# A change to a kernel

A Trainium2 kernel in raw Bass. Each change is traced through the code before it is run; then its result is given, and at the end why.

## The inputs

From the reference program:

~~~python
kernel_name = 'mk_flamingo_gated_d1_seqx_r4_c88f54'
~~~

The reference program's inputs, by name, type and shape:

~~~text
x: float32 [32, 112, 256]
ctx_1024: float32 [32, 375, 256]
g_xattn: float32 [1]
g_ffn: float32 [1]
L0_xattn_Wq: float32 [256, 256]
L0_xattn_bq: float32 [256]
L0_xattn_Wk: float32 [256, 256]
L0_xattn_bk: float32 [256]
L0_xattn_Wv: float32 [256, 256]
L0_xattn_bv: float32 [256]
L0_xattn_Wo: float32 [256, 256]
L0_xattn_bo: float32 [256]
L0_xattn_w1: float32 [64, 3]
L0_xattn_b1: float32 [64]
L0_xattn_w2: float32 [64, 64]
L0_xattn_b2: float32 [64]
L0_xattn_w3: float32 [1, 64]
L0_xattn_b3: float32 [1]
L0_ffn_w_gate: float32 [1024, 256]
L0_ffn_w_up: float32 [1024, 256]
L0_ffn_w_down: float32 [256, 1024]
~~~

## The kernel

This version passes the check below. Parts that the changes do not touch are left out, as marked.

~~~python
import math
from contextlib import ExitStack
import concourse.bass as bass
from concourse import mybir
F32 = mybir.dt.float32
BF16 = mybir.dt.bfloat16
ALU = mybir.AluOpType
ACT = mybir.ActivationFunctionType
AX = mybir.AxisListType
B, SQ, SK, D = 32, 112, 375, 256
H, DK = 16, 16
P = 128
C = D // P
HG = P // DK
KC = 3
KR = SK // KC
# ... lines 17 to 24 left out
PARTS = 3
K_STACK = [0, 1, 2, 0, 1, 0]
STACK = len(K_STACK) * DK
# ... lines 28 to 36 stand in the diff
        def sb(name, shape, dt=F32):
            return es.enter_context(nc.sbuf_tensor(name, shape, dt))
        def ps(name, shape, dt=F32):
            return es.enter_context(nc.psum_tensor(name, shape, dt))
        def sem(name):
            return es.enter_context(nc.semaphore(name))
# ... lines 43 to 48 left out
        gx, tg = sb("gx_sb", [P, 1]), sb("tg_sb", [P, 1])
        ident, identb = sb("ident_sb", [P, P]), sb("identb_sb", [P, P], BF16)
        hmask = sb("hmask_sb", [P, HG])
        tgbo = sb("tgbo", [P, D])
        st1, mv = sb("st1", [SQ, B, 6]), sb("mv", [SQ, B, 2])
        rstd, vpe, sdev = sb("rstd", [SQ, B]), sb("vpe", [SQ, B]), sb("sdev", [SQ, B])
        ctxt = sb("ctxt", [P, RING, C, SK])
# ... lines 56 to 65 stand in the diff
        stats = sb("stats", [SQ, RING, H, 6])
        fa, fb, fc, fd = (sb(f"f{i}", [SQ, 2 * H]) for i in "abcd")
        prod, prodm = sb("prod", [P, 2, C]), sb("prodm", [P, 2, HG, C])
        hid1, hid2 = sb("hid1", [DH, 2 * H]), sb("hid2", [DH, 2 * H])
# ... lines 70 to 73 left out
        rl, on, onn, ong = sb("rl", [SQ, H]), sb("on", [SQ, D]), sb("onn", [SQ, D]), sb("ong", [SQ, D])
        ot, xb = sb("ot", [P, C, SQ]), sb("xb", [SQ, D])
        p_s = [ps(f"p_s{i}", [P, 2, 512]) for i in range(2)]
        p_t = [ps(f"p_t{i}", [P, 512]) for i in range(2)]
# ... lines 78 to 84 stand in the diff
        s_prp, s_pra = sem("s_setup_pool"), sem("s_setup_act")
        s_xn, s_xt, s_xtc = sem("s_xn"), sem("s_xt"), sem("s_xt_copied")
# ... lines 87 to 94 stand in the diff
        s_feat, s_fx = sem("s_feats"), sem("s_feat_chain")
        s_h1, s_g1, s_h2, s_g2, s_h3, s_lt, s_ltx, s_c = (sem(f"s_mlp_{i}") for i in ("h1", "g1", "h2", "g2", "h3", "logt", "clip", "c"))
        s_st, s_e2, s_pv, s_oc = sem("s_scores_t"), sem("s_exp2"), sem("s_pv"), sem("s_o_copied")
        s_ob, s_rl, s_on, s_onx, s_ong = (sem(f"s_o_{i}") for i in ("back", "recip", "normed", "guard_chain", "guarded"))
# ... lines 99 to 119 stand in the diff
                return n % 2 == 0 and 2 <= n <= B
# ... lines 121 to 161 stand in the diff
            for dst, name in ((bq, "bq"), (bk, "bk"), (bv, "bv"), (bo, "bo"), (w2t, "w2t"), (w3b, "w3b"),
                              (b1, "b1"), (b2, "b2"), (b3, "b3"), (gx, "gx")):
                sp.dma_start(dst[:, :], cst[name]).then_inc(s_w, 16)
# ... lines 165 to 254 stand in the diff
            def chain(ins):
                steps[0] += 1
# ... lines 257 to 272 left out
            for b in range(B):
                last = nc.vector.bn_aggr(mv[:, b], st1[:, b])
            chain(last)
            chain(nc.vector.tensor_scalar(vpe[:, :], mv[:, :, 1], EPS, None, ALU.add))
# ... lines 277 to 327 stand in the diff
                    nc.vector.scalar_tensor_tensor(out=fb[:, :], in0=fb[:, :], scalar=even * odd / SK, in1=fb[:, :], op0=ALU.mult, op1=ALU.mult).then_inc(s_fx, 1)
                    upto(4)
                    nc.vector.tensor_tensor(prodm[:, :, :, :], prod[:, :, :].unsqueeze(2).to_broadcast([P, 2, HG, C]),
                                            hmask[:, :].unsqueeze(1).unsqueeze(3).to_broadcast([P, 2, HG, C]), ALU.mult)
                    upto(6)
                    nc.vector.tensor_tensor(fc[:, :], fc[:, :], fb[:, :], ALU.add).then_inc(s_fx, 1)
# ... lines 334 to 362 stand in the diff
                                                       bv[0:KR, :].rearrange("k (h d) -> k h d", d=DK), ALU.add)
# ... lines 364 to 417 stand in the diff
                                                    bias=nm[:, ne % RING, h:h + 1])
                    last.then_inc(s_e1, 1)
                r = t - BACK - 1
# ... lines 421 to 585 stand in the diff
        def sb(name, shape, dt=F32):
            return es.enter_context(nc.sbuf_tensor(name, shape, dt))
        def ps(name, shape, dt=F32):
            return es.enter_context(nc.psum_tensor(name, shape, dt))
        def sem(name):
            return es.enter_context(nc.semaphore(name))
# ... lines 592 to 599 left out
        mv, rstd, vpe, sdev = sb("mv2", [SQ, B, 2]), sb("rstd2", [SQ, B]), sb("vpe2", [SQ, B]), sb("sdev2", [SQ, B])
# ... lines 601 to 603 left out
        xn = [sb(f"fxn{i}", [SQ, D]) for i in range(2)]
# ... lines 605 to 617 left out
        s_w = [sem(f"s_f_{i}") for i in ("gate_weights", "up_weights", "down_weights")]
        s_c, s_pre, s_pra, s_prp, s_tot = (sem(f"s_f_{i}") for i in ("constants", "setup_dve", "setup_act", "setup_pool", "wtotals"))
        s_xn, s_xmx, s_xsc, s_xinv, s_xr, s_xq, s_xt, s_xtc = (sem(f"s_f_{i}") for i in (
            "xn", "xmax", "xscale", "xinverse", "xround", "xquant", "xt", "xt_copied"))
        s_g, s_u, s_sg, s_h, s_hmx, s_hsc, s_hinv, s_hr, s_hq = (sem(f"s_f_{i}") for i in (
            "gated", "up", "silu", "h", "hmax", "hscale", "hinverse", "hround", "hquant"))
        s_ht, s_htc, s_y, s_yo = (sem(f"s_f_{i}") for i in ("ht", "ht_copied", "down", "y"))
        s_out = [sem("s_f_out0"), sem("s_f_out1")]
        s_gate = sem("s_ffn_gate")
        XN, XMAX, XROUND, XT, GU, SILU, MUL, HROUND, HT, HTC, DOWN, OUT = 5, 4, 3, 2, 1, 1, 0, -1, -2, -2, -2, -3
# ... lines 628 to 630 left out
        def timeline(engine, slot):
            for s in range(FIRST, FROM):
                slot(s, 0)
            with engine.Fori(0, TURNS2) as j:
                for u in range(2):
                    slot(FROM + u, 2 * j)
            for s in range(FROM + 2 * TURNS2, LAST):
                slot(s, 0)
        block = es.enter_context(nc.Block())
        @block.sync
        def _(sp):
            for i, name in enumerate(("wgt", "wut", "wdt")):
                sp.dma_start(wraw[i][:, :], cst[name].rearrange("(c p) o -> p c o", p=P)).then_inc(s_w[i], 16)
            sp.dma_start(ident[:, :], cst["ident"]).then_inc(s_c, 16)
            sp.dma_start(gf[:, :], cst["gf"]).then_inc(s_c, 16)
            def slot(s, o):
                n = s + OUT
                if 0 <= n < B:
                    out = out_d[n + o]
                    sp.wait_ge(s_yo, n + 1 + o)
                    sp.dma_start(out, yo[n % 2][:, :]).then_inc(s_out[n % 2], 16)
            timeline(sp, slot)
            for i in range(2):
                sp.wait_ge(s_out[i], 16 * (B // 2))
        @block.gpsimd
        def _(pool):
            nc.gpsimd.memset(ones[:, :], 1.0).then_inc(s_prp, 1)
        @block.vector
        def _(dve):
            def chain(ins, value):
                ins.then_inc(s_pre, 1)
                dve.wait_ge(s_pre, value)
# ... lines 663 to 685 left out
            def slot(s, o):
# ... lines 687 to 742 left out
        def _(act):
# ... lines 744 to 750 left out
            def slot(s, o):
                n = s + XROUND
                if 0 <= n < B:
# ... lines 754 to 757 left out
                    nc.scalar.activation(xr[n % 2][:, :], xn[n % 2][:, :], ACT.Copy, scale=xinv[:, bass.ds(n + o, 1)], bias=ROUND).then_inc(s_xr, 1)
                n = s + XN
                if 0 <= n < B:
                    if n >= 2:
                        act.wait_ge(s_xr, n - 1 + o)
                    act.sem_inc(s_gate, 1)
                    nc.scalar.activation(xn[n % 2][:, :], res[:, n + o, :], ACT.Identity, scale=rstd[:, bass.ds(n + o, 1)],
                                         bias=nmr[:, bass.ds(n + o, 1)]).then_inc(s_xn, 1)
                n = s + HROUND
                if 0 <= n < B:
# ... lines 768 to 770 left out
                    act.sem_inc(s_gate, 1)
                    nc.scalar.activation(hr[n % 2][:, :], hh[n % 2][:, :], ACT.Copy, scale=hinv[:, bass.ds(n + o, 1)], bias=ROUND).then_inc(s_hr, 1)
# ... lines 773 to 779 left out
                if 0 <= n < B:
                    act.wait_ge(s_xt, n + 1 + o)
                    if n >= 2:
                        act.wait_ge(s_u, 2 * n - 2 + 2 * o)
                    nc.scalar.copy(xqt[n % 2][:, :, :], p_xt[:, :, :]).then_inc(s_xtc, 1)
                n = s + SILU
                if 0 <= n < B:
                    for hf in range(2):
# ... lines 788 to 790 left out
                        act.sem_inc(s_gate, 1)
# ... lines 792 to 794 left out
        def _(pe):
            pe.wait_ge(s_pre, 5)
            pe.wait_ge(s_prp, 1)
# ... lines 798 to 804 left out
            def slot(s, o):
                n = s + HT
                if 0 <= n < B:
                    pe.wait_ge(s_hq, n + 1 + o)
                    if n > 0:
                        pe.wait_ge(s_htc, n + o)
                    for c in range(FC):
                        last = nc.tensor.transpose(p_ht[:, c, :], hq[n % 2][:, c * P:(c + 1) * P], identb[0:SQ, 0:SQ])
                    last.then_inc(s_ht, 1)
                n = s + XT
                if 0 <= n < B:
                    pe.wait_ge(s_xq, n + 1 + o)
                    if n > 0:
                        pe.wait_ge(s_xtc, n + o)
                    for c in range(C):
                        last = nc.tensor.transpose(p_xt[:, c, :], xq[n % 2][:, c * P:(c + 1) * P], identb[0:SQ, 0:SQ])
                    last.then_inc(s_xt, 1)
                n = s + GU
                if 0 <= n < B:
                    pe.wait_ge(s_xtc, n + 1 + o)
                    if n == 0:
                        pe.wait_ge(s_pre, 13)
                    for hf in range(2):
                        if n > 0:
                            pe.wait_ge(s_sg, 2 * n + hf - 1 + 2 * o)
                        product(p_g[hf], 0, xqt[n % 2], hf).then_inc(s_g, 1)
                    for hf in range(2):
                        if n > 0:
                            pe.wait_ge(s_h, 2 * n + hf - 1 + 2 * o)
                        product(p_u[hf], 1, xqt[n % 2], hf).then_inc(s_u, 1)
                n = s + DOWN
                if 0 <= n < B:
                    pe.wait_ge(s_htc, n + 1 + o)
                    if n == 0:
                        pe.wait_ge(s_pre, 15)
                    if n >= 2:
                        pe.wait_ge(s_yo, n - 1 + o)
                    for k in range(FC):
                        last = nc.tensor.matmul(p_y[n % 2][0:SQ, 0:D], hqt[n % 2][:, k, :], wq8[2][:, k * D:(k + 1) * D], start=(k == 0), stop=(k == FC - 1))
# ... lines 844 to 850 stand in the diff
def kernel(x, ctx_1024, g_xattn, g_ffn, L0_xattn_Wq, L0_xattn_bq, L0_xattn_Wk, L0_xattn_bk, L0_xattn_Wv, L0_xattn_bv,
           L0_xattn_Wo, L0_xattn_bo, L0_xattn_w1, L0_xattn_b1, L0_xattn_w2, L0_xattn_b2, L0_xattn_w3, L0_xattn_b3,
# ... lines 853 to 881 left out
~~~

## The check

Each version is built for the chip and then run in the instruction-level simulator with its race detector on. The run must end, and the outputs must be finite and agree with the reference within bounds. A version can fail by a data race, a semaphore race, a deadlock, NaN or inf, wrong values, a read of memory that it has not written, or a refusal by the build. The simulator fills memory that was never written with NaN and refuses most reads of bytes that still belong to an earlier tile.

## Change 1, to the kernel above

~~~diff
--- before.py
+++ after.py
@@ -28,9 +28,10 @@
 MROW = STACK
 SLOTS = 8
 RING = 4
+KRING = 5
+SRING = 6
+AHEAD = 2
 BACK = 20
-LOOP_FROM = 6
-TURNS = (B - 2 - LOOP_FROM) // RING
 def attention(nc, cst, x_d, ctx_d, qbounce, res, st2):
     es = ExitStack()
     with es:
@@ -56,10 +57,10 @@
         xn, xnt = sb("xn", [SQ, D]), sb("xnt", [P, C, SQ])
         kp, qp = sb("kp", [P, 2, C, PARTS, SK], BF16), sb("qp", [P, 2, PARTS, C, SQ], BF16)
         r1k, r1q = sb("r1k", [P, C, SK]), sb("r1q", [P, C, SQ])
-        kst = [sb(f"kst{i}", [MROW + PARTS, H, SK], BF16) for i in range(RING)]
-        qst = [sb(f"qst{i}", [MROW + PARTS, H, SQ], BF16) for i in range(RING)]
+        kst = [sb(f"kst{i}", [MROW + PARTS, H, SK], BF16) for i in range(KRING)]
+        qst = [sb(f"qst{i}", [MROW + PARTS, H, SQ], BF16) for i in range(KRING)]
         va = [sb(f"va{i}", [KR, KC, H, VW]) for i in range(RING)]
-        sumk, sumq = sb("sumk", [P, RING, C]), sb("sumq", [P, RING, C])
+        sumk, sumq = sb("sumk", [P, SRING, C]), sb("sumq", [P, SRING, C])
         nm = sb("nm", [SQ, RING, H])
         nmp, nmr, nmt = sb("nmp", [SQ, PARTS, H], BF16), sb("nmr", [SQ, H]), sb("nmt", [PARTS * H, SQ], BF16)
         ex = sb("ex", [SQ, 4, SK])
@@ -78,7 +79,6 @@
         RIDE, RIDE_M = KC * SQ, (KC + 1) * SQ
         p_o = ps("p_o", [P, H // 4, SQ])
         p_m = ps("p_m", [P, 512])
-        s_gate = sem("s_gate")
         s_w, s_x, s_k = sem("s_weights"), sem("s_x_loaded"), sem("s_consts")
         s_ctx = [sem(f"s_ctx{i}") for i in range(RING)]
         s_pre = sem("s_setup_dve")
@@ -87,8 +87,8 @@
         s_kmm, s_kp0, s_kr1, s_kp1, s_kp2 = (sem(f"s_k_{i}") for i in ("projected", "part0", "rest1", "part1", "part2"))
         s_qmm, s_qp0, s_qr1, s_qp1, s_qp2 = (sem(f"s_q_{i}") for i in ("projected", "part0", "rest1", "part1", "part2"))
         s_vmm, s_vc = sem("s_v_projected"), sem("s_v_copied")
-        s_kst = [sem(f"s_kstack{i}") for i in range(RING)]
-        s_qst = [sem(f"s_qstack{i}") for i in range(RING)]
+        s_kst = [sem(f"s_kstack{i}") for i in range(KRING)]
+        s_qst = [sem(f"s_qstack{i}") for i in range(KRING)]
         s_qd = sem("s_q_in_dram")
         s_s, s_max, s_e1, s_bn = sem("s_scores"), sem("s_max"), sem("s_exp1"), sem("s_bn")
         s_mp, s_mpx, s_mt, s_mtc, s_mrow = sem("s_m_split"), sem("s_m_chain"), sem("s_m_transposed"), sem("s_m_copied"), sem("s_m_rows")
@@ -99,21 +99,17 @@
         s_ott, s_otc, s_op, s_xb, s_x2 = sem("s_ot"), sem("s_ot_copied"), sem("s_o_projected"), sem("s_xb"), sem("s_x2")
         WEIGHTS = 15
         TGBO = 3
-        def count(per_batch, n_s, j, extra=0):
-            return per_batch * n_s + extra + (RING * per_batch) * j
-        def ring_count(per_use, n_s, j, ring=RING):
-            return per_use * (n_s // ring + 1) + (RING // ring * per_use) * j
-        def pair_count(n_s, j):
-            return n_s // 2 + 2 * j
-        def held(engine, value):
-            return value if isinstance(value, int) else engine.snap(value)
+        def count(per_batch, n, extra=0):
+            return per_batch * n + extra
+        def ring_count(per_use, n, ring):
+            return per_use * (n // ring + 1)
         ORDER = [(0, "K0"), (1, "K1"), (2, "OP"), (3, "H2"), (3, "Q"), (4, "V0"), (5, "V1"), (6, "OB")]
         RIDERS = {0: ["OT"], 1: ["XT", "MT"], 2: ["H1"], 3: ["H3"]}
         def active(piece, n):
             if piece in ("V0", "V1"):
                 return 0 <= n < B
             if piece in ("XT", "K0", "K1", "Q"):
-                return 0 <= n + 1 < B
+                return 0 <= n + AHEAD < B
             if piece == "MT":
                 return 0 <= n - 1 < B
             if piece in ("H1", "H2", "H3"):
@@ -121,41 +117,36 @@
             if piece in ("OT", "OP"):
                 return 0 <= n - 4 < B
             return 0 <= n - 3 < B
-        def emptied(piece, n, j):
-            f, m, m4 = n + 1, n - 3, n - 4
+        def emptied(piece, n):
+            f, m, m4 = n + AHEAD, n - 3, n - 4
             return {
-                "MT": lambda: (s_mtc, count(1, n, j)), "XT": lambda: (s_xtc, count(1, f, j, 1)),
-                "K0": lambda: (s_kr1, count(2, f, j, 1)), "K1": lambda: (s_kr1, count(2, f, j, 2)),
-                "Q": lambda: (s_qr1, count(2, f, j, 2)),
-                "V0": lambda: (s_vc, count(2, n, j, 1)), "V1": lambda: (s_vc, count(2, n, j, 2)),
-                "H1": lambda: (s_g1, pair_count(n, j)), "H2": lambda: (s_g2, pair_count(n, j)),
-                "H3": lambda: (s_lt, pair_count(n, j)),
-                "OB": lambda: (s_on, count(1, m, j, 1)), "OT": lambda: (s_otc, count(1, m4, j, 1)),
-                "OP": lambda: (s_x2, count(1, m4, j, 1)),
+                "MT": lambda: (s_mtc, count(1, n)), "XT": lambda: (s_xtc, count(1, f, 1)),
+                "K0": lambda: (s_kr1, count(2, f, 1)), "K1": lambda: (s_kr1, count(2, f, 2)),
+                "Q": lambda: (s_qr1, count(2, f, 2)),
+                "V0": lambda: (s_vc, count(2, n, 1)), "V1": lambda: (s_vc, count(2, n, 2)),
+                "H1": lambda: (s_g1, n // 2), "H2": lambda: (s_g2, n // 2),
+                "H3": lambda: (s_lt, n // 2),
+                "OB": lambda: (s_on, count(1, m, 1)), "OT": lambda: (s_otc, count(1, m4, 1)),
+                "OP": lambda: (s_x2, count(1, m4, 1)),
             }[piece]()
-        def before(piece, n, j):
+        def before(piece, n):
             names = [q for _, q in ORDER]
             at = names.index(piece)
-            while n >= -1:
+            while n >= -AHEAD:
                 at -= 1
                 if at < 0:
                     n, at = n - 1, len(names) - 1
-                if n >= -1 and active(names[at], n):
-                    return emptied(names[at], n, j)
+                if n >= -AHEAD and active(names[at], n):
+                    return emptied(names[at], n)
             return None
-        def timeline(engine, slot):
-            for t in range(-SLOTS, SLOTS * LOOP_FROM):
-                slot(t, 0)
-            with engine.Fori(0, TURNS) as j:
-                for u in range(SLOTS * RING):
-                    slot(SLOTS * LOOP_FROM + u, j)
-            for t in range(SLOTS * (LOOP_FROM + RING * TURNS), SLOTS * (B + 4)):
-                slot(t, 0)
+        def timeline(slot):
+            for t in range(-SLOTS * AHEAD, SLOTS * (B + 4)):
+                slot(t)
         block = es.enter_context(nc.Block())
         @block.sync
         def _(sp):
             sp.dma_start(res[:, :, :], x_d.rearrange("b s d -> s b d")).then_inc(s_x, 16)
-            for i in range(2):
+            for i in range(3):
                 sp.dma_start(ctxt[:, i], ctx_d[i].rearrange("(c p) k -> p c k", p=P)).then_inc(s_ctx[i], 16)
             for dst, name in ((wq, "wqt"), (wk, "wkt"), (wv, "wvt"), (wo, "wot")):
                 sp.dma_start(dst[:, :, :], cst[name].rearrange("(c p) o -> p c o", p=P)).then_inc(s_w, 16)
@@ -165,90 +156,84 @@
             sp.dma_start(w1b[:, :, :], cst["w1b"]).then_inc(s_w, 16)
             sp.dma_start(ident[:, :], cst["ident"]).then_inc(s_k, 16)
             sp.dma_start(hmask[:, :], cst["hmask"]).then_inc(s_k, 16)
-            def slot(t, j):
+            def slot(t):
                 n, p = divmod(t, SLOTS)
-                f = n + 1
-                if p == 0 and n >= 0 and n + 2 < B:
-                    src = ctx_d[held(sp, n + 2 + RING * j)]
-                    if n >= 2:
-                        sp.wait_ge(s_vmm, count(2, n - 2, j, 2))
-                    sp.dma_start(ctxt[:, (n + 2) % RING], src.rearrange("(c p) k -> p c k", p=P)).then_inc(s_ctx[(n + 2) % RING], 16)
+                f = n + AHEAD
+                if p == 0 and n >= 0 and n + 3 < B:
+                    if n >= 1:
+                        sp.wait_ge(s_vmm, count(2, n - 1, 2))
+                    sp.dma_start(ctxt[:, (n + 3) % RING], ctx_d[n + 3].rearrange("(c p) k -> p c k", p=P)).then_inc(s_ctx[(n + 3) % RING], 16)
                 if p == 1 and 0 <= n - 1 < B:
                     b = n - 1
-                    sp.wait_ge(s_mtc, count(1, b, j, 1))
-                    sp.dma_start(qst[b % RING][MROW:MROW + PARTS], nmt[:, :]).then_inc(s_mrow, 16)
+                    sp.wait_ge(s_mtc, count(1, b, 1))
+                    sp.dma_start(qst[b % KRING][MROW:MROW + PARTS], nmt[:, :]).then_inc(s_mrow, 16)
                 if p == 4 and f < B:
-                    if f >= RING:
-                        sp.wait_ge(s_st, count(2 * SLOTS, f - RING, j, 2 * SLOTS))
-                        sp.sem_inc(s_gate, 1)
-                    sp.wait_ge(s_kp2, count(2, f, j, 2))
+                    if f >= KRING:
+                        sp.wait_ge(s_st, count(2 * SLOTS, f - KRING, 2 * SLOTS))
+                    sp.wait_ge(s_kp2, count(2, f, 2))
                     for i, part in enumerate(K_STACK):
                         for c in range(C):
-                            dst = kst[f % RING][i * DK:(i + 1) * DK].rearrange("d (h c) k -> d h c k", c=C)[:, :, c, :]
-                            sp.dma_start(dst, kp[:, f % 2, c, part, :]).then_inc(s_kst[f % RING], 16)
-                    sp.wait_ge(s_qp2, count(1, f, j, 1))
-                    sp.dma_start(qbounce[f % RING].rearrange("r (p c) q -> p r (c q)", c=C),
+                            dst = kst[f % KRING][i * DK:(i + 1) * DK].rearrange("d (h c) k -> d h c k", c=C)[:, :, c, :]
+                            sp.dma_start(dst, kp[:, f % 2, c, part, :]).then_inc(s_kst[f % KRING], 16)
+                    sp.wait_ge(s_qp2, count(1, f, 1))
+                    sp.dma_start(qbounce[f % KRING].rearrange("r (p c) q -> p r (c q)", c=C),
                                  qp[:, f % 2].rearrange("p r c q -> p r (c q)")).then_inc(s_qd, 16)
-                    sp.wait_ge(s_qd, count(16, f, j, 16))
+                    sp.wait_ge(s_qd, count(16, f, 16))
                     for row, first in ((0, 0), (3, 1), (5, 2)):
-                        src = qbounce[f % RING][first:PARTS].rearrange("r (d h) q -> (r d) (h q)", d=DK)
-                        dst = qst[f % RING][row * DK:(row + PARTS - first) * DK].rearrange("p h q -> p (h q)")
-                        sp.dma_start(dst, src).then_inc(s_qst[f % RING], 16)
-            timeline(sp, slot)
+                        src = qbounce[f % KRING][first:PARTS].rearrange("r (d h) q -> (r d) (h q)", d=DK)
+                        dst = qst[f % KRING][row * DK:(row + PARTS - first) * DK].rearrange("p h q -> p (h q)")
+                        sp.dma_start(dst, src).then_inc(s_qst[f % KRING], 16)
+            timeline(slot)
         @block.gpsimd
         def _(pool):
             for i in range(RING):
                 nc.gpsimd.memset(va[i][:, :, :, DK:VW], 1.0).then_inc(s_prp, 1)
-                pool.wait_ge(s_prp, 2 * i + 1)
+                pool.wait_ge(s_prp, i + 1)
+            for i in range(KRING):
                 nc.gpsimd.memset(kst[i][MROW:MROW + PARTS, :, :], 1.0).then_inc(s_prp, 1)
-                pool.wait_ge(s_prp, 2 * i + 2)
-            def slot(t, j):
+                pool.wait_ge(s_prp, RING + i + 1)
+            def slot(t):
                 n, p = divmod(t, SLOTS)
-                f, m = n + 1, n - 3
+                f, m = n + AHEAD, n - 3
                 if p == 0 and 0 <= n - 1 < B:
                     b = n - 1
                     src = nm[:, b % RING, :]
-                    pool.wait_ge(s_max, count(SLOTS, b, j, SLOTS))
+                    pool.wait_ge(s_max, count(SLOTS, b, SLOTS))
                     if b > 0:
-                        pool.wait_ge(s_mt, count(1, b, j))
-                    pool.sem_inc(s_gate, 1)
+                        pool.wait_ge(s_mt, count(1, b))
                     nc.gpsimd.tensor_scalar(nmp[:, 0], src, 1.0, 0.0, ALU.mult, ALU.add).then_inc(s_mpx, 1)
-                    pool.wait_ge(s_mpx, count(3, b, j, 1))
+                    pool.wait_ge(s_mpx, count(3, b, 1))
                     nc.gpsimd.tensor_tensor(nmr[:, :], src, nmp[:, 0], ALU.subtract).then_inc(s_mpx, 1)
-                    pool.wait_ge(s_mpx, count(3, b, j, 2))
-                    pool.sem_inc(s_gate, 1)
+                    pool.wait_ge(s_mpx, count(3, b, 2))
                     nc.gpsimd.tensor_scalar(nmp[:, 1], nmr[:, :], 1.0, 0.0, ALU.mult, ALU.add).then_inc(s_mpx, 1)
-                    pool.wait_ge(s_mpx, count(3, b, j, 3))
+                    pool.wait_ge(s_mpx, count(3, b, 3))
                     nc.gpsimd.tensor_tensor(nmp[:, 2], nmr[:, :], nmp[:, 1], ALU.subtract).then_inc(s_mp, 1)
                 if p in (0, 1) and f < B:
                     c = p
-                    pool.wait_ge(s_kr1, count(2, f, j, c + 1))
-                    pool.sem_inc(s_gate, 1)
+                    pool.wait_ge(s_kr1, count(2, f, c + 1))
                     nc.gpsimd.tensor_scalar(kp[:, f % 2, c, 1], r1k[:, c], 1.0, 0.0, ALU.mult, ALU.add).then_inc(s_kp1, 1)
-                    pool.wait_ge(s_kp1, count(2, f, j, c + 1))
+                    pool.wait_ge(s_kp1, count(2, f, c + 1))
                     nc.gpsimd.tensor_tensor(kp[:, f % 2, c, 2], r1k[:, c], kp[:, f % 2, c, 1], ALU.subtract).then_inc(s_kp2, 1)
                 if p == 3 and f < B:
-                    pool.wait_ge(s_qr1, count(2, f, j, 2))
-                    pool.sem_inc(s_gate, 1)
+                    pool.wait_ge(s_qr1, count(2, f, 2))
                     nc.gpsimd.tensor_scalar(qp[:, f % 2, 1], r1q[:, :, :], 1.0, 0.0, ALU.mult, ALU.add).then_inc(s_qp1, 1)
-                    pool.wait_ge(s_qp1, count(1, f, j, 1))
+                    pool.wait_ge(s_qp1, count(1, f, 1))
                     nc.gpsimd.tensor_tensor(qp[:, f % 2, 0], r1q[:, :, :], qp[:, f % 2, 1], ALU.subtract).then_inc(s_qp2, 1)
                 if p == 6 and 0 <= m < B:
                     if m == 0:
                         pool.wait_ge(s_x, 16)
                         pool.wait_ge(s_pre, TGBO)
                     if m > 0:
-                        pool.wait_ge(s_x2, count(1, m, j))
-                    nc.gpsimd.tensor_tensor(xb[:, :], res[:, m + RING * j, :], tgbo[0:SQ, :], ALU.add).then_inc(s_xb, 1)
-                    pool.wait_ge(s_on, count(1, m, j, 1))
-                    pool.sem_inc(s_gate, 1)
+                        pool.wait_ge(s_x2, count(1, m))
+                    nc.gpsimd.tensor_tensor(xb[:, :], res[:, m, :], tgbo[0:SQ, :], ALU.add).then_inc(s_xb, 1)
+                    pool.wait_ge(s_on, count(1, m, 1))
                     nc.gpsimd.tensor_scalar(onn[:, :], on[:, :], 0.0, -FLT_MAX, ALU.min, ALU.max).then_inc(s_onx, 1)
                     nc.gpsimd.tensor_scalar(on[:, :], on[:, :], FLT_MAX, 0.0, ALU.min, ALU.max).then_inc(s_onx, 1)
                     if m > 0:
-                        pool.wait_ge(s_ott, count(1, m, j))
-                    pool.wait_ge(s_onx, count(2, m, j, 2))
+                        pool.wait_ge(s_ott, count(1, m))
+                    pool.wait_ge(s_onx, count(2, m, 2))
                     nc.gpsimd.tensor_tensor(ong[:, :], onn[:, :], on[:, :], ALU.add).then_inc(s_ong, 1)
-            timeline(pool, slot)
+            timeline(slot)
         @block.vector
         def _(dve):
             steps = [0]
@@ -277,51 +262,51 @@
             dve.wait_ge(s_pra, 2)
             chain(nc.vector.reciprocal(rstd[:, :], sdev[:, :]))
             odd, even = float(SK // 2), float(SK - SK // 2)
-            def slot(t, j):
+            def slot(t):
                 n, p = divmod(t, SLOTS)
-                f, m, m4 = n + 1, n - 3, n - 4
+                f, m, m4 = n + AHEAD, n - 3, n - 4
                 if p == 0 and f < B:
                     if f > 0:
-                        dve.wait_ge(s_xt, count(1, f, j))
-                    nc.vector.tensor_scalar(xn[:, :], res[:, f + RING * j, :], mv[:, f + RING * j, 0:1], rstd[:, bass.ds(f + RING * j, 1)],
+                        dve.wait_ge(s_xt, count(1, f))
+                    nc.vector.tensor_scalar(xn[:, :], res[:, f, :], mv[:, f, 0:1], rstd[:, f:f + 1],
                                             ALU.subtract, ALU.mult).then_inc(s_xn, 1)
                 if p == 4 and n % 2 == 0 and 2 <= n <= B:
-                    dve.wait_ge(s_lt, pair_count(n, j))
+                    dve.wait_ge(s_lt, n // 2)
                     nc.vector.tensor_scalar(lt1[:, :], lt[:, :], LOG_T_MIN, LOG_T_MAX, ALU.max, ALU.min).then_inc(s_ltx, 1)
-                    dve.wait_ge(s_ltx, 3 * (n // 2) - 1 + 6 * j)
+                    dve.wait_ge(s_ltx, 3 * (n // 2) - 1)
                     if n > 2:
-                        dve.wait_ge(s_c, pair_count(n, j) - 1)
+                        dve.wait_ge(s_c, n // 2 - 1)
                     nc.vector.tensor_scalar(lt2[:, :], lt1[:, :], -math.log(2.0), None, ALU.add).then_inc(s_ltx, 1)
                 if 0 <= t - 2 < SLOTS * B:
                     nb, pb = divmod(t - 2, SLOTS)
-                    dve.wait_ge(s_e1, count(SLOTS, nb, j, pb + 1))
+                    dve.wait_ge(s_e1, count(SLOTS, nb, pb + 1))
                     for i in range(2):
                         last = nc.vector.bn_stats(stats[:, nb % RING, 2 * pb + i], ex[:, 2 * (t % 2) + i, :])
                     last.then_inc(s_bn, 1)
                 if 0 <= t < SLOTS * B:
-                    dve.wait_ge(s_s, count(SLOTS, n, j, p + 1))
+                    dve.wait_ge(s_s, count(SLOTS, n, p + 1))
                     nc.vector.tensor_reduce(nm[:, n % RING, 2 * p:2 * p + 2], p_s[t % 2][0:SQ, :, 0:SK], axis=AX.X, op=ALU.max,
                                             negate=True).then_inc(s_max, 1)
                 if p in (0, 1) and f < B:
                     c = p
-                    dve.wait_ge(s_kp0, count(2, f, j, c + 1))
+                    dve.wait_ge(s_kp0, count(2, f, c + 1))
                     if f > 0:
-                        dve.wait_ge(s_kp2, count(2, f - 1, j, c + 1))
+                        dve.wait_ge(s_kp2, count(2, f - 1, c + 1))
                     nc.vector.scalar_tensor_tensor(out=r1k[:, c], in0=p_m[:, 0:SK], scalar=bk[:, c:c + 1], in1=kp[:, f % 2, c, 0],
                                                    op0=ALU.add, op1=ALU.subtract).then_inc(s_kr1, 1)
                 if p == 1 and n % 2 == 0 and 2 <= n <= B:
-                    r0 = (n - 2) % RING
+                    r0, t0 = (n - 2) % RING, (n - 2) % SRING
                     sv = stats[:, r0:r0 + 2].rearrange("q b h s -> q (b h) s")
                     me, ve, mo, vo = sv[:, :, 1], sv[:, :, 2], sv[:, :, 4], sv[:, :, 5]
                     def upto(i):
-                        dve.wait_ge(s_fx, 7 * (n // 2 - 1) + i + (7 * 2) * j)
-                    dve.wait_ge(s_bn, count(SLOTS, n, j))
+                        dve.wait_ge(s_fx, 7 * (n // 2 - 1) + i)
+                    dve.wait_ge(s_bn, count(SLOTS, n))
                     if n > 2:
-                        dve.wait_ge(s_h1, pair_count(n, j) - 1)
+                        dve.wait_ge(s_h1, n // 2 - 1)
                     nc.vector.scalar_tensor_tensor(out=fa[:, :], in0=me, scalar=even / odd, in1=mo, op0=ALU.mult, op1=ALU.add).then_inc(s_fx, 1)
                     nc.vector.tensor_tensor(fb[:, :], me, mo, ALU.subtract).then_inc(s_fx, 1)
                     nc.vector.tensor_tensor(fc[:, :], ve, vo, ALU.add).then_inc(s_fx, 1)
-                    nc.vector.tensor_tensor(prod[:, :, :], sumq[:, r0:r0 + 2, :], sumk[:, r0:r0 + 2, :], ALU.mult).then_inc(s_fx, 1)
+                    nc.vector.tensor_tensor(prod[:, :, :], sumq[:, t0:t0 + 2, :], sumk[:, t0:t0 + 2, :], ALU.mult).then_inc(s_fx, 1)
                     upto(1)
                     nc.vector.reciprocal(fa[:, :], fa[:, :]).then_inc(s_fx, 1)
                     upto(2)
@@ -334,29 +319,29 @@
                     upto(5)
                     nc.vector.tensor_tensor(fd[:, :], fa[:, :], fa[:, :], ALU.mult).then_inc(s_ltx, 1)
                     upto(7)
-                    dve.wait_ge(s_ltx, 3 * (n // 2) - 2 + 6 * j)
+                    dve.wait_ge(s_ltx, 3 * (n // 2) - 2)
                     nc.vector.tensor_tensor(fd[:, :], fd[:, :], fc[:, :], ALU.mult).then_inc(s_feat, 1)
                 if p == 2 and 0 <= m4 < B:
-                    dve.wait_ge(s_op, count(1, m4, j, 1))
-                    dve.wait_ge(s_xb, count(1, m4, j, 1))
-                    nc.vector.scalar_tensor_tensor(out=res[:, m4 + RING * j, :], in0=p_m[0:SQ, 0:D], scalar=tg[0:SQ, 0:1], in1=xb[:, :],
+                    dve.wait_ge(s_op, count(1, m4, 1))
+                    dve.wait_ge(s_xb, count(1, m4, 1))
+                    nc.vector.scalar_tensor_tensor(out=res[:, m4, :], in0=p_m[0:SQ, 0:D], scalar=tg[0:SQ, 0:1], in1=xb[:, :],
                                                    op0=ALU.mult, op1=ALU.add).then_inc(s_x2, 1)
                 if p == 3 and 0 <= m4 < B:
-                    dve.wait_ge(s_x2, count(1, m4, j, 1))
-                    nc.vector.bn_stats(st2[:, m4 + RING * j, :], res[:, m4 + RING * j, :])
+                    dve.wait_ge(s_x2, count(1, m4, 1))
+                    nc.vector.bn_stats(st2[:, m4, :], res[:, m4, :])
                 if p == 3 and f < B:
-                    dve.wait_ge(s_qp0, count(2, f, j, 2))
+                    dve.wait_ge(s_qp0, count(2, f, 2))
                     if f > 0:
-                        dve.wait_ge(s_qp2, count(1, f, j))
+                        dve.wait_ge(s_qp2, count(1, f))
                     for c in range(C):
                         nc.vector.scalar_tensor_tensor(out=r1q[:, c], in0=p_m[:, c * SQ:(c + 1) * SQ], scalar=bq[:, c:c + 1], in1=qp[:, f % 2, 2, c],
                                                        op0=ALU.add, op1=ALU.subtract).then_inc(s_qr1, 1)
                 if p in (4, 5) and 0 <= n < B:
                     if p == 4 and n == 0:
-                        dve.wait_ge(s_prp, 2 * RING)
+                        dve.wait_ge(s_prp, RING + KRING)
                     if p == 4 and n >= RING:
-                        dve.wait_ge(s_pv, count(4, n - RING, j, 4))
-                    dve.wait_ge(s_vmm, count(2, n, j, p - 3))
+                        dve.wait_ge(s_pv, count(4, n - RING, 4))
+                    dve.wait_ge(s_vmm, count(2, n, p - 3))
                     for ch in ((0, 1) if p == 4 else (2,)):
                         last = nc.vector.tensor_tensor(va[n % RING][:, ch, :, 0:DK],
                                                        p_m[0:KR, (ch % 2) * D:(ch % 2 + 1) * D].rearrange("k (h d) -> k h d", d=DK),
@@ -364,54 +349,54 @@
                     last.then_inc(s_vc, 1)
                 if p == 6 and 0 <= m < B:
                     ob = p_m[0:SQ, 0:H * VW].rearrange("q (h v) -> q h v", v=VW)
-                    dve.wait_ge(s_ob, count(1, m, j, 1))
+                    dve.wait_ge(s_ob, count(1, m, 1))
                     nc.vector.reciprocal(rl[:, :], ob[:, :, DK]).then_inc(s_rl, 1)
-                    dve.wait_ge(s_rl, count(1, m, j, 1))
+                    dve.wait_ge(s_rl, count(1, m, 1))
                     if m > 0:
-                        dve.wait_ge(s_ong, count(1, m, j))
+                        dve.wait_ge(s_ong, count(1, m))
                     nc.vector.tensor_tensor(on[:, :].rearrange("q (h d) -> q h d", d=DK), ob[:, :, 0:DK],
                                             rl[:, :].unsqueeze(2).to_broadcast([SQ, H, DK]), ALU.mult).then_inc(s_on, 1)
-            timeline(dve, slot)
+            timeline(slot)
         @block.scalar
         def _(act):
             act.wait_ge(s_w, 16 * WEIGHTS)
             nc.scalar.activation(tg[:, :], gx[:, :], ACT.Tanh).then_inc(s_pra, 1)
             act.wait_ge(s_pre, 10)
             nc.scalar.activation(sdev[:, :], vpe[:, :], ACT.Sqrt).then_inc(s_pra, 1)
-            def slot(t, j):
+            def slot(t):
                 n, p = divmod(t, SLOTS)
-                f, m, m4 = n + 1, n - 3, n - 4
+                f, m, m4 = n + AHEAD, n - 3, n - 4
                 pair = n % 2 == 0 and 2 <= n <= B
                 if p == 1 and 0 <= m4 < B:
-                    act.wait_ge(s_ott, count(1, m4, j, 1))
+                    act.wait_ge(s_ott, count(1, m4, 1))
                     if m4 > 0:
-                        act.wait_ge(s_op, count(1, m4, j))
+                        act.wait_ge(s_op, count(1, m4))
                     for c in range(C):
                         last = nc.scalar.copy(ot[:, c, :], p_t[c][:, RIDE:RIDE + SQ])
                     last.then_inc(s_otc, 1)
                 if p == 2 and 0 <= n - 1 < B:
                     b = n - 1
-                    act.wait_ge(s_mt, count(1, b, j, 1))
+                    act.wait_ge(s_mt, count(1, b, 1))
                     if b > 0:
-                        act.wait_ge(s_mrow, count(16, b, j))
+                        act.wait_ge(s_mrow, count(16, b))
                     nc.scalar.copy(nmt[:, :], p_t[0].ap().bitcast(BF16)[0:PARTS * H, 2 * RIDE_M:2 * RIDE_M + SQ]).then_inc(s_mtc, 1)
                 if p == 2 and f < B:
-                    act.wait_ge(s_xt, count(1, f, j, 1))
+                    act.wait_ge(s_xt, count(1, f, 1))
                     if f > 0:
-                        act.wait_ge(s_qmm, count(1, f, j))
+                        act.wait_ge(s_qmm, count(1, f))
                     for c in range(C):
                         last = nc.scalar.copy(xnt[:, c, :], p_t[c][:, RIDE:RIDE + SQ])
                     last.then_inc(s_xtc, 1)
                 if p == 3 and pair:
-                    act.wait_ge(s_h2, pair_count(n, j))
+                    act.wait_ge(s_h2, n // 2)
                     if n > 2:
-                        act.wait_ge(s_h3, pair_count(n, j) - 1)
+                        act.wait_ge(s_h3, n // 2 - 1)
                     nc.scalar.activation(hid2[:, :], p_m[0:DH, 0:2 * H], ACT.Gelu, bias=b2[:, 0:1]).then_inc(s_g2, 1)
                 if 0 <= t - 1 < SLOTS * B:
                     ne, pe_ = divmod(t - 1, SLOTS)
-                    act.wait_ge(s_max, count(SLOTS, ne, j, pe_ + 1))
+                    act.wait_ge(s_max, count(SLOTS, ne, pe_ + 1))
                     if t - 1 >= 2:
-                        act.wait_ge(s_bn, count(SLOTS, ne, j, pe_ - 1))
+                        act.wait_ge(s_bn, count(SLOTS, ne, pe_ - 1))
                     for i in range(2):
                         h = 2 * pe_ + i
                         last = nc.scalar.activation(ex[:, 2 * ((t - 1) % 2) + i, :], p_s[(t - 1) % 2][0:SQ, i, 0:SK], ACT.Exp,
@@ -421,165 +406,163 @@
                 if 0 <= r < SLOTS * B:
                     nr, pr = divmod(r, SLOTS)
                     if r % 2 == 0 and r >= 4:
-                        act.wait_ge(s_pv, count(4, nr, j, pr // 2 - 1))
+                        act.wait_ge(s_pv, count(4, nr, pr // 2 - 1))
                     for i in range(2):
                         h = 2 * pr + i
-                        act.wait_ge(s_st, count(2 * SLOTS, nr, j, h + 1))
+                        act.wait_ge(s_st, count(2 * SLOTS, nr, h + 1))
                         if h == 0 and nr % 2 == 0:
-                            act.wait_ge(s_c, nr // 2 + 1 + 2 * j)
+                            act.wait_ge(s_c, nr // 2 + 1)
                         nc.scalar.activation(pt[:, (2 * r + i) % 8], p_t[i][0:KR, 0:RIDE].rearrange("k (c q) -> k c q", c=KC), ACT.Exp,
                                              scale=ct[0:KR, nr % RING, h:h + 1]).then_inc(s_e2, 1)
                 if p == 2 and pair:
-                    act.wait_ge(s_h1, pair_count(n, j))
+                    act.wait_ge(s_h1, n // 2)
                     if n > 2:
-                        act.wait_ge(s_h2, pair_count(n, j) - 1)
+                        act.wait_ge(s_h2, n // 2 - 1)
                     nc.scalar.activation(hid1[:, :], p_t[0][0:DH, RIDE:RIDE + 2 * H], ACT.Gelu, bias=b1[:, 0:1]).then_inc(s_g1, 1)
                 if p == 3 and pair:
-                    act.wait_ge(s_h3, pair_count(n, j))
+                    act.wait_ge(s_h3, n // 2)
                     nc.scalar.activation(lt[:, :], p_t[0][:, RIDE:RIDE + 2 * H], ACT.Identity, bias=b3[:, 0:1]).then_inc(s_lt, 1)
                 if p == 4 and pair:
-                    act.wait_ge(s_ltx, 3 * (n // 2) + 6 * j)
+                    act.wait_ge(s_ltx, 3 * (n // 2))
                     r0 = (n - 2) % RING
                     nc.scalar.activation(ct[:, r0:r0 + 2].rearrange("p b h -> p (b h)"), lt2[:, :], ACT.Exp, scale=-1.0).then_inc(s_c, 1)
                 if p in (0, 1) and f < B:
                     c = p
-                    act.wait_ge(s_kmm, count(2, f, j, c + 1))
+                    act.wait_ge(s_kmm, count(2, f, c + 1))
                     if f >= 2 and c == 0:
-                        act.wait_ge(s_kst[(f - 2) % RING], ring_count(192, f - 2, j))
+                        act.wait_ge(s_kst[(f - 2) % KRING], ring_count(192, f - 2, KRING))
                     nc.scalar.activation(kp[:, f % 2, c, 0], p_m[:, 0:SK], ACT.Identity, bias=bk[:, c:c + 1],
-                                         accum_out=sumk[:, f % RING, c:c + 1]).then_inc(s_kp0, 1)
+                                         accum_out=sumk[:, f % SRING, c:c + 1]).then_inc(s_kp0, 1)
                 if p == 3 and f < B:
-                    act.wait_ge(s_qmm, count(1, f, j, 1))
+                    act.wait_ge(s_qmm, count(1, f, 1))
                     if f >= 2:
-                        act.wait_ge(s_qd, count(16, f - 2, j, 16))
+                        act.wait_ge(s_qd, count(16, f - 2, 16))
                     for c in range(C):
                         nc.scalar.activation(qp[:, f % 2, 2, c], p_m[:, c * SQ:(c + 1) * SQ], ACT.Identity, bias=bq[:, c:c + 1],
-                                             accum_out=sumq[:, f % RING, c:c + 1]).then_inc(s_qp0, 1)
+                                             accum_out=sumq[:, f % SRING, c:c + 1]).then_inc(s_qp0, 1)
                 if p == 5 and 0 <= m < B:
-                    act.wait_ge(s_pv, count(4, m, j, 4))
+                    act.wait_ge(s_pv, count(4, m, 4))
                     if m > 0:
-                        act.wait_ge(s_ob, count(1, m, j))
+                        act.wait_ge(s_ob, count(1, m))
                     nc.scalar.copy(oa[:, :, :], p_o[:, :, :]).then_inc(s_oc, 1)
-            timeline(act, slot)
+            timeline(slot)
         @block.tensor
         def _(pe):
             pe.wait_ge(s_pre, 11)
-            def take(piece, n, j):
-                free = before(piece, n, j)
+            def take(piece, n):
+                free = before(piece, n)
                 if free is not None:
                     pe.wait_ge(*free)
-            def slot(t, j):
+            def slot(t):
                 n, p = divmod(t, SLOTS)
-                f, m, m4 = n + 1, n - 3, n - 4
+                f, m, m4 = n + AHEAD, n - 3, n - 4
                 mm = nc.tensor.matmul
                 if p == 3 and active("H2", n):
-                    take("H2", n, j)
-                    pe.wait_ge(s_g1, pair_count(n, j))
-                    pe.sem_inc(s_gate, 1)
+                    take("H2", n)
+                    pe.wait_ge(s_g1, n // 2)
                     mm(p_m[0:DH, 0:2 * H], w2t[:, :], hid1[:, :], start=True, stop=True).then_inc(s_h2, 1)
                 if 0 <= t < SLOTS * B:
                     if p == 0:
-                        pe.wait_ge(s_kst[n % RING], ring_count(192, n, j))
-                        pe.wait_ge(s_qst[n % RING], ring_count(48, n, j))
+                        pe.wait_ge(s_kst[n % KRING], ring_count(192, n, KRING))
+                        pe.wait_ge(s_qst[n % KRING], ring_count(48, n, KRING))
                     if t >= 2:
-                        pe.wait_ge(s_e1, count(SLOTS, n, j, p - 1))
+                        pe.wait_ge(s_e1, count(SLOTS, n, p - 1))
                     for i in range(2):
                         h = 2 * p + i
-                        last = mm(p_s[t % 2][0:SQ, i, 0:SK], qst[n % RING][0:STACK, h, :], kst[n % RING][0:STACK, h, :], start=True, stop=True)
+                        last = mm(p_s[t % 2][0:SQ, i, 0:SK], qst[n % KRING][0:STACK, h, :], kst[n % KRING][0:STACK, h, :], start=True, stop=True)
                     last.then_inc(s_s, 1)
                 if p in (0, 1) and f < B:
                     c = p
-                    take(f"K{c}", n, j)
+                    take(f"K{c}", n)
                     if c == 0:
-                        pe.wait_ge(s_ctx[f % RING], ring_count(16, f, j))
+                        pe.wait_ge(s_ctx[f % RING], ring_count(16, f, RING))
                     for k in range(C):
                         last = mm(p_m[:, 0:SK], wk[:, k, c * P:(c + 1) * P], ctxt[:, f % RING, k, :], start=(k == 0), stop=(k == C - 1))
                     last.then_inc(s_kmm, 1)
                 if p == 2 and active("OP", n):
-                    take("OP", n, j)
-                    pe.wait_ge(s_otc, count(1, m4, j, 1))
+                    take("OP", n)
+                    pe.wait_ge(s_otc, count(1, m4, 1))
                     for k in range(C):
                         last = mm(p_m[0:SQ, 0:D], ot[:, k, :], wo[:, k, :], start=(k == 0), stop=(k == C - 1))
                     last.then_inc(s_op, 1)
                 if p == 3 and f < B:
-                    take("Q", n, j)
-                    pe.wait_ge(s_xtc, count(1, f, j, 1))
+                    take("Q", n)
+                    pe.wait_ge(s_xtc, count(1, f, 1))
                     for c in range(C):
                         for k in range(C):
                             last = mm(p_m[:, c * SQ:(c + 1) * SQ], wq[:, k, c * P:(c + 1) * P], xnt[:, k, :], start=(k == 0), stop=(k == C - 1))
                     last.then_inc(s_qmm, 1)
                 if p in (4, 5) and 0 <= n < B:
-                    take(f"V{p - 4}", n, j)
+                    take(f"V{p - 4}", n)
                     for ch in ((0, 1) if p == 4 else (2,)):
                         for k in range(C):
                             last = mm(p_m[0:KR, (ch % 2) * D:(ch % 2 + 1) * D], ctxt[:, n % RING, k, ch * KR:(ch + 1) * KR], wv[:, k, :],
                                       start=(k == 0), stop=(k == C - 1))
                     last.then_inc(s_vmm, 1)
                 if p == 6 and active("OB", n):
-                    take("OB", n, j)
-                    pe.wait_ge(s_oc, count(1, m, j, 1))
+                    take("OB", n)
+                    pe.wait_ge(s_oc, count(1, m, 1))
                     for g4 in range(H // 4):
                         last = nc.tensor.transpose(p_m[0:SQ, g4 * P:(g4 + 1) * P], oa[:, g4, :], ident[:, :])
                     last.then_inc(s_ob, 1)
                 for piece in RIDERS.get(p - 1, []):
                     if active(piece, n):
-                        pe.wait_ge(*emptied(piece, n, j))
+                        pe.wait_ge(*emptied(piece, n))
                 r = t - BACK
                 if 0 <= r < SLOTS * B:
                     nr, pr = divmod(r, SLOTS)
                     if pr == 0:
-                        pe.wait_ge(s_mrow, count(16, nr, j, 16))
+                        pe.wait_ge(s_mrow, count(16, nr, 16))
                         if nr == 0:
-                            pe.wait_ge(s_prp, 2 * RING)
+                            pe.wait_ge(s_prp, RING + KRING)
                     for i in range(2):
                         h = 2 * pr + i
                         if r > 0:
-                            pe.wait_ge(s_e2, count(2 * SLOTS, nr, j, h - 1))
+                            pe.wait_ge(s_e2, count(2 * SLOTS, nr, h - 1))
                         for c in range(KC):
-                            last = mm(p_t[i][0:KR, c * SQ:(c + 1) * SQ], kst[nr % RING][:, h, c * KR:(c + 1) * KR], qst[nr % RING][:, h, :], start=True, stop=True)
+                            last = mm(p_t[i][0:KR, c * SQ:(c + 1) * SQ], kst[nr % KRING][:, h, c * KR:(c + 1) * KR], qst[nr % KRING][:, h, :], start=True, stop=True)
                         last.then_inc(s_st, 1)
                 if SLOTS * B <= r < SLOTS * B + SLOTS and p < 4:
                     pe.wait_ge(s_e2, 2 * SLOTS * B)
                 if p == 0 and active("OT", n):
-                    pe.wait_ge(s_ong, count(1, m4, j, 1))
+                    pe.wait_ge(s_ong, count(1, m4, 1))
                     for c in range(C):
                         last = nc.tensor.transpose(p_t[c][:, RIDE:RIDE + SQ], ong[:, c * P:(c + 1) * P], ident[0:SQ, 0:SQ])
                     last.then_inc(s_ott, 1)
                 if p == 1 and active("XT", n):
-                    pe.wait_ge(s_xn, count(1, f, j, 1))
+                    pe.wait_ge(s_xn, count(1, f, 1))
                     for c in range(C):
                         last = nc.tensor.transpose(p_t[c][:, RIDE:RIDE + SQ], xn[:, c * P:(c + 1) * P], ident[0:SQ, 0:SQ])
                     last.then_inc(s_xt, 1)
                 if p == 1 and active("MT", n):
-                    pe.wait_ge(s_mp, count(1, n - 1, j, 1))
-                    pe.sem_inc(s_gate, 1)
+                    pe.wait_ge(s_mp, count(1, n - 1, 1))
                     nc.tensor.transpose(p_t[0].ap().bitcast(BF16)[0:PARTS * H, 2 * RIDE_M:2 * RIDE_M + SQ], nmp[:, :, :].rearrange("q r h -> q (r h)"),
                                         identb[0:SQ, 0:SQ]).then_inc(s_mt, 1)
                 if p == 2 and active("H1", n):
-                    pe.wait_ge(s_feat, pair_count(n, j))
+                    pe.wait_ge(s_feat, n // 2)
                     r0 = (n - 2) % RING
                     hp = p_t[0][0:DH, RIDE:RIDE + 2 * H]
                     mm(hp, w1b[:, 0], prodm[:, :, :, :].rearrange("p b h c -> p (b h c)"), start=True, stop=False)
                     mm(hp, w1b[0:SQ, 1], nm[:, r0:r0 + 2].rearrange("q b h -> q (b h)"), start=False, stop=False)
                     mm(hp, w1b[0:SQ, 2], fd[:, :], start=False, stop=True).then_inc(s_h1, 1)
                 if p == 3 and active("H3", n):
-                    pe.wait_ge(s_g2, pair_count(n, j))
+                    pe.wait_ge(s_g2, n // 2)
                     mm(p_t[0][:, RIDE:RIDE + 2 * H], w3b[:, :], hid2[:, :], start=True, stop=True).then_inc(s_h3, 1)
                 g = r - 2
                 if 0 <= g < SLOTS * B and g % 2 == 1:
                     ng, pg = divmod(g, SLOTS)
                     grp = pg // 2
-                    pe.wait_ge(s_e2, count(2 * SLOTS, ng, j, 4 * grp + 4))
+                    pe.wait_ge(s_e2, count(2 * SLOTS, ng, 4 * grp + 4))
                     if grp == 0:
-                        pe.wait_ge(s_vc, count(2, ng, j, 2))
+                        pe.wait_ge(s_vc, count(2, ng, 2))
                         if ng > 0:
-                            pe.wait_ge(s_oc, count(1, ng, j))
+                            pe.wait_ge(s_oc, count(1, ng))
                     for c in range(KC):
                         for i in range(4):
                             last = mm(p_o[VW * i:VW * (i + 1), grp, :], va[ng % RING][:, c, 4 * grp + i, :], pt[:, (2 * (g - 1) + i) % 8, c, :],
                                       start=(c == 0), stop=(c == KC - 1))
                     last.then_inc(s_pv, 1)
-            timeline(pe, slot)
+            timeline(slot)
 def ffn(nc, cst, res, st2, out_d):
     es = ExitStack()
     with es:
@@ -844,7 +827,7 @@
                     last.then_inc(s_y, 1)
             timeline(pe, slot)
 def gated_block(nc, x_d, ctx_d, cst, out_d):
-    qbounce = nc.dram_tensor("qbounce", (RING, PARTS, DK * H, SQ), BF16).ap()
+    qbounce = nc.dram_tensor("qbounce", (KRING, PARTS, DK * H, SQ), BF16).ap()
     with nc.sbuf_tensor("res", [SQ, B, D], F32) as res, nc.sbuf_tensor("st2", [SQ, B, 6], F32) as st2:
         attention(nc, cst, x_d, ctx_d, qbounce, res, st2)
         ffn(nc, cst, res, st2, out_d)
~~~

### Trace

1. Hunks in order.
   - Constants: KRING=5, SRING=6 and AHEAD=2 arrive; LOOP_FROM and TURNS go.
   - Buffers: kst/qst go from 4 to 5, and sumk/sumq from 4 to 6 entries.
   - Semaphores: s_gate is removed; s_kst/s_qst have 5 each.
   - Helpers: `count`, `ring_count`, `emptied`, `before` and `timeline` lose `j`. The timeline is fully unrolled, t=-16..287.
   - Sync: three ctx preloads, load n+3 instead of n+2, rings of 5.
   - Pool: memsets are split, f=n+2, gates removed.
   - Vector, scalar, tensor: f=n+2, `t0` for sums, prp target RING+KRING.
   - DRAM: qbounce has 5 entries.

2. Does SBUF still fit? Bytes per partition:
   - res 32768, st2 768, ctxt 4·2·375·4=12000, kp 9000, qp 2688, r1k+r1q 3896.
   - kst 5·12000=60000, qst 5·3584=17920.
   - va: `p_o[VW*i:VW*(i+1)]` with column tiles starting at 32j gives VW=32, so 4·6144=24576.
   - ex 6000, pt 8·3·112·4=10752, stats 1536, four projection weights 8192, bv/bo/tgbo 3072.
   - xn+xnt 1920, on/onn/ong 3072, ot+xb 1920, oa 1792, ident/identb/hmask 800, st1/mv/rstd and the like 1408.
   - nm, nmp, nmr, nmt, sums, features, hid, prod, rl and ct come to about 2000.

   The running sum is 33536, 45536, 57224, 61120, 121120, 139040, 163616, 169616, 180368, 181904, 190096, 193168, 195088, 198160, 200080, 201872, 202672, 204080, about 206080. The small MLP weights and lt/lt1/lt2 add perhaps 1500 to 3000. The Trainium skill's SBUF page leaves about 208 KiB = 212992 usable. The margin is about 4 to 5 KB. Some declarations are left out, so this closes only as far as the printed shapes go.

3. Context ring, 4 slots. Batches 0,1,2 are preloaded. At n=0, batch 3 goes to slot 3, which is fresh. At n=1, `sp.wait_ge(s_vmm, count(2, n - 1, 2))` is 2, and batch 4 goes to slot 0, whose last reader is V1(0), the second increment. At n=28 the wait is 56 and batch 31 loads; n=29 stops on `n + 3 < B`. K(n+2) at slot n needs the load issued at n-1; K(2) at n=0 uses a preload. The wait is `ring_count(16, f, RING)`: f=4 waits 32. The next increment of that semaphore is issued after V1(f), which PE reaches after the wait. Neither a race nor a mixed count appears.

4. kst/qst ring. At f=5 (n=3) SP waits s_st ≥ 16, all of S_T(0). S_T(b) occupies t=8b+20..8b+27, so batch f-5=n-3 ends at t=8n+3, before SP's p=4. This is the relation the old f-4 with f=n+1 had. PE does not need batch f until slot f, so no cycle forms. Scores for batch f-5 precede its S_T in PE order, and MATMULs complete in program order. Semaphore values: n=5 waits s_kst[0] ≥ 384 and s_qst[0] ≥ 96, matching 12·16 and 3·16 per use; n=31 uses index 1, 192·7=1344.

5. The mask rows: the DMA writes `qst[b % KRING][MROW:MROW + PARTS]` at slot b+1. The previous user b-5 was drained by the s_st wait at slot b-2. S_T reads index nr%KRING after s_mrow ≥ 16(nr+1). ACT waits s_mrow ≥ 16b before overwriting nmt, so two row DMAs never fill one count together.

6. qbounce[f%5]: its readers for f-5 finished before PE passed s_qst for S(f-5), hence before the s_st wait at f. The new write is followed by `sp.wait_ge(s_qd, count(16, f, 16))`, and the three reads come after it. The DRAM shape has KRING entries.

7. kp/qp, two slots. ACT at f=2 (n=0) waits s_kst[0] ≥ 192, issued by SP at n=-2, p=4. At f=7 it is index 0, 192·(5//5+1)=384, correct. Parts 1 and 2 are written by Pool after s_kr1, which DVE raises after s_kp0, so they inherit the wait. For qp, `s_qd` ≥ 16(f-1) covers f-2. Pool's rewrite of r1k still sits behind DVE's s_kp2 wait for f-1.

8. sumk/sumq: could an ACT write overtake the feature read? At even n DVE reads entries t0,t0+1 with t0=(n-2)%6 in {0,2,4}; no wrap. n=2 reads 0,1; n=8 reads 0,1 (batches 6,7); n=32 reads 0,1 (30,31). ACT at slot n writes (n+2)%6. Batch 6 overwrites entry 0 at slot 4, and the read was in slot 2. ACT waited at slot 2, p=2 on s_h1; PE's H1 waited on s_feat; DVE raised that after `upto(7)`, which covers prod. Batch 7 comes later still. While DVE reads at slot n, ACT can reach batch n+3 but not n+4 before that same s_h1 chain. Reads see finished sums, since DVE already waited s_kp0 and s_qp0 for those batches.

9. p_m order. `before("K0",-2)` falls off and returns None. K1(-2) waits s_kr1≥1, Q(-2) s_kr1≥2, K0(-1) s_qr1≥2. At n=0, V0 waits s_qr1 ≥ 6 for f=2, raised at p=3 of the same n. At n=30 K and Q are inactive; V0 then waits on H2's s_g2 ≥ 15, and V0(31) waits s_x2 ≥ 28 (OP for batch 27). Each number is raised one or two slots earlier.

10. Riders: XT at n=-2 waits s_xn≥1; the next slot waits s_xtc≥1 before S_T or other use. ACT's xnt copy waits s_qmm≥f, raised by Q in the previous n. XT keeps its p=1 position relative to S_T, MT and H1; only the batch number moves.

11. Pool setup: s_prp takes 4 then 5 increments, with waits 1..4 and 5..9. DVE and PE wait RING+KRING=9. The kst rows 96:99 are disjoint from DMA rows 0:96. A further s_prp wait in the left-out vector setup cannot be checked.

12. s_gate: do its removals drop an order? No printed line waits on it, and each neighbouring wait_ge stays (s_g1 before H2, s_mp before MT, s_st and s_kp2 on SP). All waits in attention now hold Python integers. The sides ACT, Pool, DVE and PE still name every old pair of waits. `held` and `pair_count` have no printed remaining caller.

13. Tail: t runs to 287, n=35. OP and OT for m4=31 are at n=35; `f < B` stops front work at n=29. S_T ends at r=255, t=275, and PV at g=255, t=277. s_ob for m=31 is at n=34, p=6, after PV. Indices res[:, f] stop at 31.

14. Weighing: the riskiest new accesses are the sum overwrite at distance 6, closed by ACT's s_h1 wait, and ctxt slot (n+3)%4, closed by `s_vmm` ≥ 2n. The tightest resource that the change enlarges is SBUF, estimated a few KB under the limit with some lines unseen. No data race, deadlock or count mismatch was found, so the forecast is a pass, with space and unseen lines as the remaining doubt.

Verdict before the run: it passes the check (chance of passing: 83 in 100).

### Result

The version passed the check. It also gave the right result on a Trainium2 chip.

## Why change 1 passed

A near version failed with a data race:

~~~text
RaceCondition: Serialization hazard (Pool instruction with Q7 core 6 writing SBUF partitions 96-111 then Pool instruction with Q7 core 0 writing SBUF partitions 96-111): the earlier instruction is Pool instruction #8 and engine Pool is only synchronized with Pool instructions through #4 when the current instruction issues; two Q7 cores both reading, or both writing, the same 16 SBUF partitions at the same time can corrupt data and hang the Pool engine (seen on trn2 hardware). Make the Pool engine wait for the earlier instruction's completion before it issues the current one.
Earlier instruction:
[cut]
~~~

From that version to this one:

~~~diff
--- before.py
+++ after.py
@@ -189,6 +189,8 @@
             for i in range(RING):
                 nc.gpsimd.memset(va[i][:, :, :, DK:VW], 1.0).then_inc(s_prp, 1)
+                pool.wait_ge(s_prp, i + 1)
             for i in range(KRING):
                 nc.gpsimd.memset(kst[i][MROW:MROW + PARTS, :, :], 1.0).then_inc(s_prp, 1)
+                pool.wait_ge(s_prp, RING + i + 1)
             def slot(t):
                 n, p = divmod(t, SLOTS)
~~~

The place that could most easily have broken is Pool's setup. `va[i]` is [KR, ...], with KR = 125, so its memset starts at partition 0 and core 6 writes partitions 96 to 111. `kst[i][MROW:MROW + PARTS]` starts at 96, so core 0 writes there.

The buffers differ, but the rule, stated by the message, concerns two Q7 cores both writing the same 16 partitions at once. The GPSIMD page adds that consecutive Pool instructions are no barrier between cores.

`pool.wait_ge(s_prp, i + 1)` at i = 3 waits for 4, so every va memset has completed before the first kst memset. `pool.wait_ge(s_prp, RING + i + 1)` ends at 9, so the kst memsets have finished before the slots' Pool work, which starts at partition 0.

The near version lacks exactly these two waits. Its message, core 6 writing 96-111 and then core 0 writing 96-111, fits a va memset followed by a kst memset. The likely pair is the last va and the first kst memset; the message does not print the operands, and its #8 is not mapped to a line. The kernel before the change had the same protection in `2 * i + 1` and `2 * i + 2`.

Removing only one of the two waits: not run.

The trace in hindsight. Step 11 came nearest: it counts "waits 1..4 and 5..9" correctly, but tests kst rows 96:99 only against DMA rows 0:96, never against the va memsets on rows 0:125 by another core. Steps 3 to 8 close the ring reuse, though step 7 is false where it speaks of "Pool's rewrite of r1k": DVE writes r1k (`out=r1k[:, c]`) and Pool only reads it; the `s_kp2` wait that it names does guard that DVE write. Step 9's "one or two slots earlier" does not hold for every wait it lists: K0(-1) at t=-8 waits for `s_qr1` ≥ 2, raised at t=-13; the order it claims still holds.

Step 8 is false where it says "ACT can reach batch n+3". While DVE reads at an even slot n, ACT stops at its p=2 `s_h1` wait, so it has reached only batch n+2; its closure still holds.

Step 2 used unseen declarations and estimates; the pass settles that space suffices. Step 11 left a further `s_prp` wait in omitted setup open; the pass shows none that blocks.

To carry over. When a change splits or regroups Pool instructions whose operands start at different partitions, count the Q7 cores from each start and check that a completion wait stands between neighbours where different cores write the same 16 partitions, even in different buffers.
